# A change to a kernel

A Trainium2 kernel in raw Bass. Each change is traced through the code before it is run; then its result is given, and at the end why.

## The inputs

From the reference program:

~~~python
kernel_name = 'mk_flamingo_gated_d2_seqx_r8_06e8e5'
~~~

The reference program's inputs, by name, type and shape:

~~~text
x: float32 [32, 128, 128]
ctx_1024: float32 [32, 128, 128]
g_xattn: float32 [2]
g_ffn: float32 [2]
L0_xattn_Wq: float32 [128, 128]
L0_xattn_bq: float32 [128]
L0_xattn_Wk: float32 [128, 128]
L0_xattn_bk: float32 [128]
L0_xattn_Wv: float32 [128, 128]
L0_xattn_bv: float32 [128]
L0_xattn_Wo: float32 [128, 128]
L0_xattn_bo: float32 [128]
L0_ffn_Wg: float32 [128, 8]
L0_ffn_W1: float32 [8, 128, 256]
L0_ffn_W2: float32 [8, 256, 128]
L1_xattn_Wq: float32 [128, 128]
L1_xattn_Wkv: float32 [128, 256]
L1_ffn_gate_w: float32 [8, 128]
L1_ffn_w1: float32 [8, 128, 512]
L1_ffn_b1: float32 [8, 512]
L1_ffn_w2: float32 [8, 512, 128]
L1_ffn_b2: float32 [8, 128]
~~~

## The kernel

This version passes the check below. Parts that the changes do not touch are left out, as marked.

~~~python
from contextlib import ExitStack
import numpy as np
import concourse.bass as bass
from concourse import mybir
F32 = mybir.dt.float32
F16 = mybir.dt.float16
BF16 = mybir.dt.bfloat16
I32 = mybir.dt.int32
ALU = mybir.AluOpType
ACT = mybir.ActivationFunctionType
AX_X = mybir.AxisListType.X
P = 128
B = 32
D = 128
H = 16
HD = D // H
G = 4
J = 4
E = 8
T = B * P
PAIRS = B // 2
CAP = T // E
HID = (256, 512)
TILE = 256
TILES = (T // TILE + E - 1, 2 * T // TILE + E - 1)
BLOCKS = TILES[0] * (TILE // P)
REG = T + TILE
ROW = D + 4
PAD_ROW = 2 * T
LN_EPS = 1e-5
SHIFT = 16384.0
SCALE = (HD ** -0.5, D ** -0.5)
W1COLS = (HID[0], HID[1] + HID[1] // P)
WCOLS = (W1COLS[0] + HID[0], W1COLS[1] + HID[1] + D)
BITS = 2
CANDS = 2 ** BITS - 1
HIGH = 8
ROUNDS = 30 // BITS
LOW_BITS = BITS * (ROUNDS - HIGH)
GROUPS = ((0, 3), (3, 3), (6, 3), (9, 3), (12, 2), (14, 2))
NB = 6
# ... lines 42 to 98 left out
    return at, np.concatenate(cols, axis=1), rows, pads
def head(g, j):
    return 8 * (j // 2) + 2 * g + j % 2
class Chain:
    def __init__(self, engine, sem):
        self.engine, self.sem, self.before, self.n = engine, sem, 0, 0
    def mark(self, instruction):
        instruction.then_inc(self.sem, 1)
        self.n += 1
    def sync(self):
        self.engine.wait_ge(self.sem, self.before + self.n)
    def link(self, instruction):
        instruction.then_inc(self.sem, 1)
        self.n += 1
        self.engine.wait_ge(self.sem, self.before + self.n)
class Pair:
    def __init__(self, layer, quarter, r):
        self.r, self.u = r, r % 2
        self.n = quarter + (PAIRS // 4) * layer
        self.p = quarter * 4 + r
        self.g = self.n * 4 + r
        self.h = self.n * 2 + r // 2
        self.b = self.p * 2
class Group:
    def __init__(self, k):
        self.k, self.v = k, k % 2
        self.first, pairs = GROUPS[k]
        self.last = self.first + pairs - 1
        self.b, self.n = 2 * self.first, 2 * pairs
class Tile:
    def __init__(self, layer, i):
        self.i = i
        self.g = i + TILES[0] * layer
        self.u, self.t, self.f = self.g % 2, self.g % 3, self.g % 4
        self.banks = 1 + layer
        self.hb = TILES[0] * layer + i * self.banks
def program(nc, at, x_in, ctx_in, gates_in, wsq_in, wg_in, vec_in, w0_in, w1_in, const_in,
            rows_in, pads_in, out):
    normed = nc.dram_tensor("normed", [T, D], F32, kind="Internal").ap()
    xs = nc.dram_tensor("dispatched", [E * REG + E * TILE, ROW], F32, kind="Internal").ap()
    ys = [nc.dram_tensor(f"returned{k}", [rows, D], F32, kind="Internal").ap()
          for k, rows in enumerate((TILES[0] * TILE, PAD_ROW + T + 2 * E * TILE))]
    spread = nc.dram_tensor("spread", [2, 2, G, J, HD, 3, 2 * P], F16, kind="Internal").ap()
    with ExitStack() as ctx:
        ctx.enter_context(nc.allow_low_precision(reason="counts up to 32 are exact in bfloat16"))
        def sb(name, shape, dt=F32):
            return ctx.enter_context(nc.sbuf_tensor(name, shape, dt))
        X = sb("X", [P, T])
        N = sb("N", [P, B, ROW])
        QS_N2 = sb("QS_N2", [P, 8 * H * P], F16)
        N2 = QS_N2[:, 0:2 * B * D].bitcast(F32).rearrange("p (b d) -> p b d", b=B)
        CONST = sb("CONST", [P, const_in.shape[1]])
        GATES = sb("GATES", [P, 4])
        WSQ = sb("WSQ", [P, 7, D])
        WG = sb("WG", [P, 2, E])
        VEC = sb("VEC", [P, D + 3])
        LG = sb("LG", [P, B * E])
        BEFORE = sb("BEFORE", [P, P], BF16)
        ONES = sb("ONES", [P, P], BF16)
        SAME = sb("SAME", [P, P], BF16)
        ROWS = sb("ROWS", [P, 2 * B], I32)
        WALL = sb("WALL", [P, E * max(WCOLS)])
        CT = sb("CT", [P, 4, 2 * P])
        STATS = sb("STATS", [P, 2, 6])
        MV = sb("MV", [P, 2, 2, 2])
        EXPO = sb("EXPO", [P, 2])
        VE = sb("VE", [P, 2, 2])
        VE_N = sb("VE_N", [P, 2, 2])
        MINUS = sb("MINUS", [P, 2, 2])
        RSTD = sb("RSTD", [P, 2, 2])
        STATS_N = sb("STATS_N", [P, 2, 6])
        MV_N = sb("MV_N", [P, 2, 2, 2])
        RSTD_N = sb("RSTD_N", [P, 2, 2])
        OFFSET_N = sb("OFFSET_N", [P, 2, 2])
        BIAS = sb("BIAS", [P, D])
        XN = sb("XN", [P, 2, 2 * D])
        XT_HL_WR = sb("XT_HL_WR", [P, 3 * max(W1COLS)])
        XT = XT_HL_WR[:, 0:4 * D].rearrange("p (u n) -> p u n", u=2)
        HL = XT_HL_WR[:, 4 * D:12 * D].bitcast(F16).rearrange("p (u k n) -> p u k n", u=2, k=2)
        QS = QS_N2[:, 0:8 * H * P].rearrange("p (r h n) -> p r h n", r=4, h=H)
        KS = sb("KS", [P, 4, G, 2 * P], F16)
        VA = sb("VA", [P, 4, 2, H, 32])
        MX = sb("MX", [P, 2, 32])
        MH = sb("MH", [32, 2, 2, P], F16)
        PT = sb("PT", [P, 2, H, P])
        OT = sb("OT", [P, 4 * P])
        RC = sb("RC", [P, 2 * H])
        OK = sb("OK", [P, 2 * D])
        OKT = sb("OKT", [P, 2 * D])
        NT = sb("NT", [P, 2 * D])
        SHX = sb("SHX", [P, NB * E + NB])
        EXG = sb("EXG", [P, NB * E + NB])
        TOP = sb("TOP", [P, NB])
        SUMS = sb("SUMS", [P, NB])
        DEN = sb("DEN", [P, NB])
        M12 = sb("M12", [P, NB * E])
        CUM = sb("CUM", [P, NB * E])
        SH2 = sb("SH2", [P, NB * E])
        CHOICE = sb("CHOICE", [P, 2, NB * E])
        PLACED = sb("PLACED", [P, 2, NB * E])
        MASKG = sb("MASKG", [P, 2, 1 + NB, E], BF16)
        SHARE = sb("SHARE", [P, E], BF16)
        STARTF = sb("STARTF", [P, max(TILES)])
        PICK = sb("PICK", [P, 4, 2])
        PR = sb("PR", [P, B, E])
        RA = sb("RA", [P, E, B])
        RB = sb("RB", [P, E, B])
        RK = sb("RK", [P, E, B])
        RX = sb("RX", [P, 1 + E * B])
        W0 = sb("W0", [P, B])
        CUT = sb("CUT", [P, 2, B], I32)
        LIST = sb("LIST", [P, BLOCKS], I32)
        FIRST_IDS = sb("FIRST_IDS", [P, BLOCKS])
        MASK = sb("MASK", [P, E, B], BF16)
        SM = sb("SM", [P, 8, B])
        CN = sb("CN", [P, E], BF16)
        EX = sb("EX", [P, 8, E])
        PRT = PT[:, 0, 0:2, :].rearrange("p h q -> p (h q)")
        HITS = PT[:, 1, 0:2 * CANDS, :].rearrange("p h q -> p (h q)").rearrange("p (m n) -> p m n", m=CANDS)
        BITS_I = PT[:, 0, 2:4, :].rearrange("p h q -> p (h q)").bitcast(I32)
        LOW_I = PT[:, 0, 4:6, :].rearrange("p h q -> p (h q)").bitcast(I32)
        LOWS = PT[:, 0, 6:8, :].rearrange("p h q -> p (h q)")
        COUNT = sb("COUNT", [P, CANDS], BF16)
        CAND = sb("CAND", [P, CANDS])
        PRE = sb("PRE", [P, CANDS])
        PASSED = sb("PASSED", [P, CANDS])
        NPASS = sb("NPASS", [P, 1])
        FOUND = sb("FOUND", [P, 3], I32)
        THR = sb("THR", [P, E])
        SLOT = sb("SLOT", [P, 2, B], I32)
        NTM = max(TILES)
        TT = sb("TT", [P, 3, NTM, E])
        TV = sb("TV", [P, 4, NTM])
        TBL = sb("TBL", [P, 2, NTM], I32)
        CNTI = sb("CNTI", [P, E], I32)
        XG = PT[:, 0].rearrange("p h q -> p (h q)")[:, 0:6 * ROW].rearrange("p (u c w) -> p u c w", u=3, c=2)
        XGT = sb("XGT", [P, 2, TILE])
        META_ROW = sb("META_ROW", [P, 4, 2], I32)
        META_W = sb("META_W", [P, 4, 2])
        WR = XT_HL_WR[:, :].rearrange("p (u n) -> p u n", u=3)
        HT = sb("HT", [P, 2, HID[1] // P, TILE])
        YG = HT[:, :, :, :].rearrange("p u m n -> p (u m n)").rearrange("p (r c d) -> p r c d", r=8, c=2)
        POS = HT[:, :, :, :].rearrange("p u m n -> p (u m n)").bitcast(BF16).rearrange("p (b n) -> p b n", b=B)
        OWN = PT[:, 0, 8:16, :].rearrange("p h q -> p (h q)").bitcast(BF16)[:, 0:B * BLOCKS].rearrange("p (b n) -> p b n", b=B)
        IDS = PT[:, 1].rearrange("p h q -> p (h q)").bitcast(BF16)[:, 0:2 * B * BLOCKS].rearrange("p (b k n) -> p b k n", b=B, k=2)
        YS = PT[:, 1].rearrange("p h q -> p (h q)")[:, 0:8 * D].rearrange("p (u c d) -> p u c d", u=4, c=2)
        bank = [ctx.enter_context(nc.psum_tensor(f"bank{k}", [P, 512], F32)) for k in range(8)]
        ST, MB, PF, PG, PA, PO = bank[0:2], bank[2:4], bank[4], bank[5], bank[6], bank[7]
        (loaded, x_loaded, experts_loaded, cx0, cx1, x_stats, x_rstd, x_norm, front_t, front_kept, qk_done, hi_done, hl_done, v_done,
         v_kept, written0, written1, spread0, spread1, m_banks, m_read, m_t, m_split, shift0, shift1, s_banks, exp_done,
         av_done, av_kept, o_t, o_kept, ok_t, ok_kept, wo_done, x_new, x_bias, bias_done, n_stats, n_rstd, n_copied, n_t,
         n_kept, lg_done, lg_kept, dve_own, pool_own, act_own, set_dve, set_pool, shifted, exp_e, lows_cut, lows_ready, candidates, counted_act,
         mask_ready, own, ids_p, ids_b, positions, listed, list_ready, normed_kept, counted, ranked, tables_ready, scattered, pads, xg0, xg1, xg2, w_loaded, w_kept, meta,
         xg_t, xg_kept, h_done, gelu_done, y_done, y_kept, sc0, sc1, sc2, sc3, yl0, yl1, yl2, yl3, xa0, xa1, xa2, so0, so1, so2, so3, yg0, yg1, yg2, yg3, combined, stored,
         settled, g_shift, g_exp, g_mask, g_rank, g_read, g_sum, g_slot, g_weight) = (
            ctx.enter_context(nc.semaphore(n)) for n in """loaded x_loaded experts_loaded cx0 cx1 x_stats x_rstd x_norm front_t
            front_kept qk_done hi_done hl_done v_done v_kept written0 written1 spread0 spread1 m_banks m_read m_t m_split
            shift0 shift1 s_banks exp_done av_done av_kept o_t o_kept ok_t ok_kept wo_done x_new x_bias bias_done
            n_stats n_rstd n_copied n_t n_kept lg_done lg_kept dve_own pool_own act_own set_dve set_pool
            shifted exp_e lows_cut lows_ready candidates counted_act mask_ready own ids_p ids_b positions listed list_ready normed_kept counted ranked tables_ready scattered pads xg0 xg1 xg2 w_loaded w_kept
            meta xg_t xg_kept h_done gelu_done y_done y_kept sc0 sc1 sc2 sc3 yl0 yl1 yl2 yl3 xa0 xa1 xa2 so0 so1 so2 so3 yg0 yg1 yg2 yg3 combined stored settled
            g_shift g_exp g_mask g_rank g_read g_sum g_slot g_weight""".split())
        WRITTEN, SPREAD = (written0, written1), (spread0, spread1)
        SHF, CXS, XGS = (shift0, shift1), (cx0, cx1), (xg0, xg1, xg2)
        SC = (sc0, sc1, sc2, sc3)
        YL = (yl0, yl1, yl2, yl3)
        XA, SO, YGS = (xa0, xa1, xa2), (so0, so1, so2, so3), (yg0, yg1, yg2, yg3)
        def before(count):
            return max(count, 0) if isinstance(count, int) else count
        def settle(engine):
            engine.sem_inc(settled, 1)
        def const(name):
            a, b = at[name]
            return CONST[:, a:b]
        ident = const("ident")
        LOADS = 6
        FIRST = B // 4
        def pair_slots(layer, slot, entering=None):
            for p in range(-4, PAIRS + (3, 5)[layer]):
                if entering:
                    entering(p)
                slot(p, lambda d: Pair(layer, (p + d) // 4, (p + d) % 4) if 0 <= p + d < PAIRS else None)
        def group(layer, last):
            for k in range(len(GROUPS)):
                if layer == 1 and Group(k).last == last:
                    return Group(k)
        def tile_slots(layer, slot):
            n = TILES[layer]
            for i in range(-2, n + 1):
                slot(lambda d: Tile(layer, i + d) if 0 <= i + d < n else None)
        def await_rows(engine, a):
            if a.g < TILES[0]:
                engine.wait_ge(XA[a.t], 32 * (a.g // 3 + 1))
            else:
                engine.wait_ge(XGS[a.t], 16 * (a.g // 3 + 1 - len(range(a.t, TILES[0], 3))))
        def await_results(engine, a):
            turns, first = a.g // 4, len(range(a.f, TILES[0], 4))
            if turns > first:
                engine.wait_ge(SC[a.f], 32 * (turns - first))
            elif turns:
                engine.wait_ge(SO[a.f], 16 * turns)
        def batch(pair, c):
            return X[:, (pair.b + c) * D:(pair.b + c + 1) * D]
        def two(pair):
            return X[:, pair.b * D:(pair.b + 2) * D].rearrange("p (c d) -> p c d", c=2)
        block = ctx.enter_context(nc.Block())
        @block.sync
        def _(sp):
# ... lines 307 to 312 left out
            def padding(p):
                if p == 0:
                    sp.dma_start(xs[E * REG:, :], pads_in[E * TILE:, :]).then_inc(pads, 16)
            def matrices(p):
                if 2 <= p < 2 + E:
                    cols = slice((p - 2) * WCOLS[1], (p - 1) * WCOLS[1])
                    sp.dma_start(WALL[:, cols], w1_in[:, cols]).then_inc(w_loaded, 16)
            AHEAD = (PAIRS, PAIRS + 1)
            def context(n):
                sp.wait_ge(qk_done, before(n.g - 1) if n.g not in AHEAD else PAIRS)
                sp.wait_ge(v_done, before(n.g - 3))
                sp.dma_start(CT[:, n.r, :], ctx_in[:, n.b * P:(n.b + 2) * P]).then_inc(CXS[n.u], 16)
            def attention_slot(p, pair):
                if a := pair(0):
                    sp.wait_ge(m_split, a.g + 1)
# ... lines 328 to 344 left out
                    def write(part, queries, keys):
                        to = spread[f.u, 0, 0, 0, :, queries, :]
                        both = bass.AP(to.tensor, to.offset, [[row, P], [P * row + (keys - queries) * 2 * P, 2], [1, 2 * P]])
                        sp.dma_start(both, HL[:, f.u, part, :].rearrange("p (k n) -> p k n", k=2)).then_inc(WRITTEN[f.u], 16)
# ... lines 349 to 357 left out
            def first_experts():
                for i in range(TILES[0]):
                    a = Tile(0, i)
                    sp.wait_ge(y_kept, a.g + 1)
                    sp.dma_start(ys[0][i * TILE:(i + 1) * TILE, :].rearrange("(c p) d -> p c d", p=P), YS[:, a.f, :, :]).then_inc(SO[a.f], 16)
                for k in range(2):
                    context(Pair(1, 0, k))
            def second_experts():
                sp.wait_ge(tables_ready, 2)
                for e in range(E):
                    r = sp.value_load(CNTI[0:1, e:e + 1], min_val=0, max_val=T)
                    sp.dma_start(xs[bass.ds(r + e * REG, TILE), :],
                                 pads_in[e * TILE:(e + 1) * TILE, :]).then_inc(pads, 16)
                sp.wait_ge(pads, 16 * (1 + E))
                sp.wait_ge(scattered, 16 * B * 2)
                for i in range(TILES[1]):
                    a = Tile(1, i)
                    sp.wait_ge(xg_t, a.g - 2)
                    sp.wait_ge(meta, before(i - 2))
                    r = sp.value_load(TBL[0:1, 0, i:i + 1], min_val=0, max_val=E * REG + (E - 1) * TILE)
                    sp.dma_start(XG[:, a.t, :, :],
                                 xs[bass.ds(r, TILE), :].rearrange("(p c) w -> p c w", c=2)).then_inc(XGS[a.t], 16)
                for r in range(4):
                    sp.wait_ge(SC[r], 32 * len([g for g in range(TILES[0], TILES[0] + TILES[1]) if g % 4 == r]))
                for k in range(4):
                    b = slice(8 * k, 8 * k + 8)
                    y = ys[1].rearrange("(b p) d -> p b d", p=P)
                    sp.dma_start(N[:, b, 0:D], y[:, B + 8 * k:B + 8 * k + 8, :]).then_inc(YL[k], 16)
                    sp.dma_start(N2[:, b, 0:D], y[:, b, :]).then_inc(YL[k], 16)
# ... lines 387 to 390 left out
            for k in range(4):
                sp.wait_ge(combined, PAIRS + k + 1)
                sp.dma_start(out[8 * k:8 * k + 8].rearrange("b p d -> p b d"),
                             X[:, 8 * k * D:(8 * k + 8) * D].rearrange("p (b d) -> p b d", b=8)).then_inc(stored, 16)
            sp.wait_ge(stored, 64)
        @block.gpsimd
        def _(pool):
# ... lines 398 to 401 left out
            pool.wait_ge(set_pool, 2)
            for r in range(4):
                nc.gpsimd.memset(QS_N2[0:96, 2 * r * H * P:2 * (r + 1) * H * P].bitcast(F32), 0.0).then_inc(set_pool, 1)
                pool.wait_ge(set_pool, r + 3)
            pool.wait_ge(loaded, 16 * LOADS)
            def attention_slot(layer):
                def slot(p, pair):
                    n, a, z = pair(4), pair(0), pair(-2)
                    todo = stores(p) if layer == 1 else []
                    if layer == 1:
                        for ahead in (4, 5) if p == -4 else (5,):
                            if g := pair(ahead):
                                gather_results(g)
                    if layer == 1 and a and not group(1, p - 5):
                        for k, b in todo[0:1]:
                            dispatch(k, b)
                        todo = todo[1:]
                    if n:
                        pool.wait_ge(x_stats, n.g + 1)
                        pool.wait_ge(x_norm, before(n.g - 1))
                        chain.link(nc.gpsimd.tensor_scalar(out=VE[:, n.u, :], in0=MV[:, n.u, :, 1], scalar1=LN_EPS, scalar2=None, op0=ALU.add))
                        nc.gpsimd.tensor_tensor(out=RSTD[:, n.u, :], in0=VE[:, n.u, :], in1=EXPO[:, :], op=ALU.pow).then_inc(x_rstd, 1)
                    if n and layer == 0:
                        if n.p == 0:
                            pool.wait_ge(bias_done, 2)
                        pool.wait_ge(x_norm, n.g + 1)
                        nc.gpsimd.tensor_tensor(out=two(n), in0=two(n), in1=BIAS[:, :].unsqueeze(1).broadcast_to([P, 2, D]),
                                                op=ALU.add).then_inc(x_bias, 1)
                    if layer == 1 and a:
                        if d := group(1, p - 5):
                            pool.wait_ge(g_weight, d.k + 1)
                        for unit, (k, b) in zip((3, 4, 5, 6), todo):
                            pool.wait_ge(s_banks, 8 * a.g - 4 + unit + 1)
                            dispatch(k, b)
                    if layer == 1 and p == PAIRS + 1:
                        for k, b in todo[0:4]:
                            dispatch(k, b)
                        todo = todo[4:]
                    if z:
                        pool.wait_ge(n_stats, z.g + 1)
                        pool.wait_ge(n_copied, before(z.g - 1))
                        nc.gpsimd.tensor_scalar(out=MINUS[:, z.u, :], in0=MV_N[:, z.u, :, 0], scalar1=-1.0, scalar2=None, op0=ALU.mult)
                        chain.link(nc.gpsimd.tensor_scalar(out=VE_N[:, z.u, :], in0=MV_N[:, z.u, :, 1], scalar1=LN_EPS, scalar2=None, op0=ALU.add))
                        chain.link(nc.gpsimd.tensor_tensor(out=RSTD_N[:, z.u, :], in0=VE_N[:, z.u, :], in1=EXPO[:, :], op=ALU.pow))
                        nc.gpsimd.tensor_tensor(out=OFFSET_N[:, z.u, :], in0=MINUS[:, z.u, :], in1=RSTD_N[:, z.u, :],
                                                op=ALU.mult).then_inc(n_rstd, 1)
                    if not a:
                        if d := group(layer, p - 5):
                            pool.wait_ge(g_weight, d.k + 1)
                        for k, b in todo:
                            dispatch(k, b)
                return slot
            def gather_results(g):
                if g.p >= 8:
                    pool.wait_ge(combined, g.p - 7)
                for c in range(2):
                    pool.indirect_dma_start(YG[:, g.p % 8, c, :], None, ys[0][:, :],
                                            bass.IndirectOffsetOnAxis(ap=SLOT[:, 0, g.b + c:g.b + c + 1], axis=0)).then_inc(YGS[g.r], 16)
            def dispatch(k, b):
                pool.indirect_dma_start(xs[:, :], bass.IndirectOffsetOnAxis(ap=SLOT[:, k, b:b + 1], axis=0),
                                        N[:, b, :], None).then_inc(scattered, 16)
            def stores(p):
                todo = []
                for k in range(len(GROUPS)):
                    d = Group(k)
                    turn = p - d.last - 5
                    if turn in (0, 1, 2):
                        count = 2 * d.n
                        ends = (0, 2, 7, 12) if d.n == 6 else (0, count, count, count)
                        todo += [(i % 2, d.b + i // 2) for i in range(ends[turn], ends[turn + 1])]
                return todo
            def first_experts():
                pool.wait_ge(own, 1)
                nc.gpsimd.tensor_tensor(out=IDS[:, :, 1, :], in0=OWN[:, :, :], in1=const("batch").unsqueeze(2).broadcast_to([P, B, BLOCKS]),
                                        op=ALU.mult).then_inc(ids_b, 1)
                pool.wait_ge(normed_kept, 16 * PAIRS)
                pool.wait_ge(list_ready, 1)
                for i in range(TILES[0]):
                    a = Tile(0, i)
                    if a.g >= 3:
                        pool.wait_ge(xg_t, a.g - 2)
                    for c in range(2):
                        pool.indirect_dma_start(XG[:, a.t, c, 0:D], None, normed[:, :],
                                                bass.IndirectOffsetOnAxis(ap=LIST[:, 2 * i + c:2 * i + c + 1], axis=0)).then_inc(XA[a.t], 16)
                for r in range(4):
                    pool.wait_ge(SO[r], 16 * len(range(r, TILES[0], 4)))
            def second_experts():
                for i in range(TILES[1]):
                    a = Tile(1, i)
                    pool.wait_ge(y_kept, a.g + 1)
                    for c in range(2):
                        pool.indirect_dma_start(ys[1][:, :], bass.IndirectOffsetOnAxis(ap=META_ROW[:, a.f, c:c + 1], axis=0),
                                                YS[:, a.f, c, :], None).then_inc(SC[a.f], 16)
            pair_slots(0, attention_slot(0))
            first_experts()
            pair_slots(1, attention_slot(1))
            second_experts()
        @block.scalar
        def _(act):
# ... lines 501 to 508 left out
            def attention_slot(layer):
                def slot(p, pair):
                    r, f, a, b, z, y = pair(2), pair(3), pair(0), pair(-1), pair(-2), pair(-3)
                    def exponentials(x, i):
                        if x:
                            c, g = i // G, i % G
                            act.wait_ge(s_banks, 8 * x.g + i + 1)
                            if g == 0:
                                act.wait_ge(av_done, before(2 * x.g + c - 1))
                            nc.scalar.activation(PT[:, c, 4 * g:4 * g + 4, :].rearrange("p j q -> p (j q)"),
                                                 ST[i % 2][:, :], ACT.Exp, scale=SCALE[layer]).then_inc(exp_done, 1)
# ... lines 520 to 571 left out
            def values_of(a):
                blocks = VA[:, a.r, :, :, :].rearrange("p c h w -> p (c h w)").rearrange("p (k e w) -> p k e w", e=4, w=2 * HD)
                return blocks[:, :, 0:4:3, 0:HD]
            def expert_layer(layer):
# ... lines 576 to 588 left out
                def slot(tile):
                    if a := tile(1):
                        act.wait_ge(xg_t, a.g + 1)
                        act.wait_ge(h_done, before(Tile(layer, a.i - 2).hb + a.banks) if a.i >= 2 else a.hb - a.i * a.banks)
                        nc.scalar.activation(XGT[:, a.u, :], bank[4 + a.u][:, 0:TILE], ACT.Copy).then_inc(xg_kept, 1)
                    if a := tile(0):
                        act.wait_ge(y_done, before(a.g - 1))
                        if layer == 0:
                            act.wait_ge(h_done, a.hb + 1)
                            nc.scalar.activation(HT[:, a.u, 0:2, :].rearrange("p m n -> p (m n)"), bank[2 * a.u][:, :],
                                                 ACT.Gelu).then_inc(gelu_done, 1)
                        else:
                            for m in range(4):
                                if m % 2 == 0:
                                    act.wait_ge(h_done, a.hb + m // 2 + 1)
                                last = nc.scalar.activation(HT[:, a.u, m, :], bank[2 * a.u + m // 2][:, TILE * (m % 2):TILE * (m % 2) + TILE],
                                                            ACT.Gelu, bias=WR[:, a.t, HID[1] + m:HID[1] + m + 1])
                            last.then_inc(gelu_done, 1)
                tile_slots(layer, slot)
            for layer in range(2):
# ... lines 609 to 611 left out
        def _(pe):
# ... lines 613 to 616 left out
            def transpose(to, of, n=P):
                return nc.tensor.transpose(to, of, ident[0:n, 0:n])
            def attention_slot(layer):
                WQ, WK, WV = (WSQ[:, 4 * layer + k, :] for k in range(3))
                def slot(p, pair):
                    f, r, m, a, b, z, y = pair(3), pair(2), pair(1), pair(0), pair(-1), pair(-2), pair(-3)
                    def scores(x, i):
                        if x:
                            c, g = i // G, i % G
                            if i == 0:
                                pe.wait_ge(SHF[x.u], 32 * (x.h + 1))
                            pe.wait_ge(exp_done, before(8 * x.g + i - 1))
                            nc.tensor.matmul(ST[i % 2][:, :].rearrange("p (j q) -> p j q", j=J),
                                             KS[0:98, x.r, g, c * P:(c + 1) * P],
                                             QS[0:98, x.r, J * g:J * g + J, c * P:(c + 1) * P],
                                             start=True, stop=True).then_inc(s_banks, 1)
                    def scores_for_maxima(i):
                        if m:
                            c, g = i // G, i % G
                            if i == 0:
                                pe.wait_ge(SPREAD[m.u], 80 * (m.h + 1))
                            pe.wait_ge(m_read, before(8 * m.g + i - 1))
                            for j in range(J):
                                last = nc.tensor.matmul(MB[i % 2][:, j * P:(j + 1) * P],
                                                        QS[0:96, m.r, J * g + j, c * P:(c + 1) * P],
                                                        KS[0:96, m.r, g, c * P:(c + 1) * P], start=True, stop=True)
                            last.then_inc(m_banks, 1)
                    scores_for_maxima(0)
                    scores(b, 4)
                    if a:
                        pe.wait_ge(m_read, 8 * a.g + 8)
                        pe.wait_ge(hl_done, r.g + 1 if r else PAIRS * (layer + 1))
                        transpose(PG[0:32, 256:256 + P], MX[:, a.u, :]).then_inc(m_t, 1)
                    if f:
# ... lines 651 to 664 left out
                    if r:
                        pe.wait_ge(front_kept, f.g + 1 if f else r.g + 1)
                        pe.wait_ge(v_kept, r.g)
                        if y:
# ... lines 669 to 702 left out
                    if d := group(layer, p - 4):
                        pe.wait_ge(g_mask, d.k + 1)
                        pe.wait_ge(o_kept, z.g + 1 if z else 2 * PAIRS)
                        rank_group(d)
                    if z and layer == 0:
# ... lines 708 to 733 left out
                def rank_group(d):
                    n = d.n
                    to = PO[:, 0:n * E].rearrange("p (b e) -> p b e", e=E)
                    mask = MASKG[:, d.v, :, :]
                    nc.tensor.matmul(to, BEFORE[:, :], mask[:, 1:n + 1, :], start=True, stop=False)
                    nc.tensor.matmul(to, ONES[:, :], SHARE[:, :].unsqueeze(1).broadcast_to([P, n, E]), start=False, stop=False)
                    for k in range(n):
                        last = nc.tensor.matmul(to[:, k:, :], ONES[:, :],
                                                mask[:, k:k + 1, :].broadcast_to([P, n - k, E]), start=False, stop=(k == n - 1))
                    last.then_inc(g_rank, 1)
                def values(b, c):
                    pe.wait_ge(exp_done, 8 * b.g + 4 * c + 4)
                    if c == 0:
                        pe.wait_ge(v_kept, b.g + 1)
                        pe.wait_ge(av_kept, b.g)
                    for j in range(J):
                        for g in range(G):
                            last = nc.tensor.matmul(PA[32 * g:32 * g + 32, 256 * c + P * (j // 2):256 * c + P * (j // 2) + P],
                                                    VA[:, b.r, c, head(g, j), :], PT[:, c, J * g + j, :],
                                                    start=(j % 2 == 0), stop=(j % 2 == 1))
                    last.then_inc(av_done, 1)
                return slot
            def rank():
                nc.tensor.matmul(PF[:, 0:E * B], BEFORE[:, :], MASK[:, :, :].rearrange("p e b -> p (e b)"), start=True, stop=True)
                nc.tensor.matmul(PG[:, 0:E * B], ONES[:, :], MASK[:, :, :].rearrange("p e b -> p (e b)"), start=True,
                                 stop=True).then_inc(ranked, 1)
            def expert_layer(layer):
# ... lines 761 to 788 left out
                M = hid // P
                def slot(tile):
                    if a := tile(1):
                        await_rows(pe, a)
                        pe.wait_ge(xg_kept, before(a.g - 1))
                        for c in range(2):
                            last = transpose(bank[4 + a.u][:, c * P:(c + 1) * P], XG[:, a.t, c, 0:D])
                        last.then_inc(xg_t, 1)
                    if a := tile(0):
                        pe.wait_ge(xg_kept, a.g + 1)
                        pe.wait_ge(w_kept, a.g + 1)
                        pe.wait_ge(gelu_done, before(a.g - 1))
                        for m in range(M):
                            last = nc.tensor.matmul(bank[2 * a.u + m // 2][:, TILE * (m % 2):TILE * (m % 2) + TILE],
                                                    WR[:, a.t, m * P:(m + 1) * P], XGT[:, a.u, :], start=True, stop=True)
                            if m % 2:
                                last.then_inc(h_done, 1)
                    if a := tile(-1):
                        pe.wait_ge(gelu_done, a.g + 1)
                        pe.wait_ge(y_kept, before(a.g - 1))
                        r = pe.value_load(TBL[0:1, 1, a.i:a.i + 1], min_val=0, max_val=(E - 1) * WCOLS[layer])
                        for c in range(2):
                            for m in range(M):
                                last = nc.tensor.matmul(bank[6 + a.u][:, c * D:(c + 1) * D], HT[:, a.u, m, c * P:(c + 1) * P],
                                                        WALL[:, bass.ds(r + (W1COLS[layer] + m * D), D)], start=(m == 0), stop=(m == M - 1))
                        last.then_inc(y_done, 1)
                pe.wait_ge(tables_ready, layer + 1)
                tile_slots(layer, slot)
# ... lines 817 to 820 left out
        def _(dve):
            V = nc.vector
# ... lines 823 to 829 left out
            V.tensor_copy(BEFORE[:, :], const("before")).then_inc(set_dve, 1)
# ... lines 831 to 840 left out
            V.tensor_scalar(out=BIAS[:, :], in0=VEC[:, 0:D], scalar1=GATES[:, 0:1], scalar2=None,
                            op0=ALU.mult).then_inc(bias_done, 1)
            def stats(pair, tmp, mv):
                V.bn_stats(out=tmp[:, 0, :], in_=batch(pair, 0))
                link(V.bn_stats(out=tmp[:, 1, :], in_=batch(pair, 1)))
                V.bn_aggr(out=mv[:, 0, :], in_=tmp[:, 0, :])
                return V.bn_aggr(out=mv[:, 1, :], in_=tmp[:, 1, :])
            def choose(d, step):
# ... lines 849 to 855 left out
                if step == 0:
                    dve.wait_ge(lg_kept, PAIRS + d.last + 1)
                    mark(V.tensor_reduce(out=TOP[:, 0:n], in_=lg, op=ALU.max, axis=AX_X))
                if step == 1:
# ... lines 860 to 872 left out
                if step == 6:
                    V.tensor_reduce(out=SHX[:, w:w + n], in_=three(SH2), op=ALU.max, axis=AX_X).then_inc(g_shift, 1)
                if step == 7:
                    dve.wait_ge(g_shift, d.k + 1)
# ... lines 877 to 895 left out
                if step == 12:
                    dve.wait_ge(g_exp, d.k + 1)
                    dve.wait_ge(g_weight, d.k)
                    V.tensor_reduce(out=SUMS[:, 0:n], in_=three(EXG), op=ALU.add, axis=AX_X).then_inc(g_sum, 1)
                second = EXG[:, w:w + n]
                if step == 15:
# ... lines 902 to 909 left out
                if step == 19:
                    dve.wait_ge(g_slot, d.k + 1)
                    V.tensor_copy(N[:, d.b:d.b + n, D + 3], SLOT[:, 0, d.b:d.b + n]).then_inc(g_weight, 1)
                if step == 13:
                    dve.wait_ge(g_rank, d.k + 1)
                    V.tensor_tensor(out=PLACED[:, :, 0:w], in0=CHOICE[:, :, 0:w], in1=PO[:, 0:w].unsqueeze(1).broadcast_to([P, 2, w]),
                                    op=ALU.mult).then_inc(g_read, 1)
                if step == 14:
                    dve.wait_ge(g_read, d.k + 1)
                    V.tensor_reduce(out=SLOT[:, :, d.b:d.b + n], in_=PLACED[:, :, 0:w].rearrange("p k (b e) -> p k b e", e=E),
                                    op=ALU.add, axis=AX_X).then_inc(g_slot, 1)
            STEPS = ((0,), (1, 2), (3, 4), (5, 6), (7, 8, 9, 10), (11,), (13,), (14,))
            def attention_slot(layer):
                def slot(p, pair):
                    def routing(u):
                        if d := group(layer, p - 4):
                            for step in STEPS[u]:
                                choose(d, step)
                        if u == 4 and (d := group(layer, p - 5)):
                            for step in (12, 15, 16, 17, 18, 19):
                                choose(d, step)
                    m, a, b, z, f, n = pair(1), pair(0), pair(-1), pair(-2), pair(3), pair(4)
                    def maxima(i):
                        if m:
                            c, g = i // G, i % G
                            if i == 0:
                                dve.wait_ge(m_t, before(m.g - 1))
                            dve.wait_ge(m_banks, 8 * m.g + i + 1)
                            V.tensor_reduce(out=MX[:, m.u, 2 * J * g + c:2 * J * (g + 1):2],
                                            in_=MB[i % 2][:, :].rearrange("p (j k) -> p j k", j=J),
                                            op=ALU.max, axis=AX_X).then_inc(m_read, 1)
                    maxima(0)
                    if a:
                        dve.wait_ge(m_t, a.g + 1)
                        dve.wait_ge(SHF[a.u], 32 * a.h)
                        top = PG[0:32, 256:256 + P]
                        link(V.tensor_scalar(out=MH[:, a.u, 0, :], in0=top, scalar1=-1.0 / SHIFT, scalar2=None, op0=ALU.mult))
                        V.scalar_tensor_tensor(out=MH[:, a.u, 1, :], in0=top, scalar=-1.0 / SHIFT,
                                               in1=MH[:, a.u, 0, :], op0=ALU.mult, op1=ALU.subtract).then_inc(m_split, 1)
                    routing(0)
                    if n and layer == 1:
                        dve.wait_ge(YGS[n.r], 32 * (n.p // 4 + 1))
                        for c in range(2):
                            last = V.scalar_tensor_tensor(out=batch(n, c), in0=YG[:, n.p % 8, c, :], scalar=W0[:, n.b + c:n.b + c + 1],
                                                          in1=batch(n, c), op0=ALU.mult, op1=ALU.add)
                        last.then_inc(combined, 1)
                        dve.wait_ge(combined, n.p + 1)
                    maxima(1)
                    if n:
                        dve.wait_ge(x_norm, before(n.g - 1))
                        dve.wait_ge(x_stats, n.g)
# ... lines 961 to 1016 left out
            def over_b(x):
                return x.unsqueeze(2).broadcast_to([P, E, B])
            def over_e(x):
                return x.unsqueeze(1).broadcast_to([P, E, B])
            def by_row(x):
                return x.rearrange("p e b -> p b e")
            def tt(out, a, b, op):
                link(V.tensor_tensor(out=out, in0=a, in1=b, op=op))
            def ts(out, a, s1, op0, s2=None, op1=None):
                link(V.tensor_scalar(out=out, in0=a, scalar1=s1, scalar2=s2, op0=op0, **({"op1": op1} if op1 else {})))
            def reduce(out, a, op):
                link(V.tensor_reduce(out=out, in_=a, op=op, axis=AX_X))
# ... lines 1029 to 1033 left out
            def first_best(values, best):
                reduce(best, by_row(values), ALU.max)
                tt(rb, values, over_e(best), ALU.is_ge)
                tt(rb, rb, less, ALU.mult)
                reduce(sm[7], by_row(rb), ALU.min)
                V.tensor_tensor(out=mask, in0=less, in1=over_e(sm[7]), op=ALU.is_equal).then_inc(mask_ready, 1)
            def ranks(n):
                dve.wait_ge(ranked, n)
                link(V.tensor_tensor_scan(out=RX[:, 1:E * B], data0=PG[:, 0:E * B - 1], data1=const("segment")[:, 1:E * B],
                                          initial=0.0, op0=ALU.add, op1=ALU.mult))
                tt(rk.rearrange("p e b -> p (e b)"), RX[:, 0:E * B], PF[:, 0:E * B], ALU.add)
            def starts():
                steps = TT[:, 0, :, :].rearrange("p i e -> p (i e)")[:, 0:2 * E * E].rearrange("p (e k) -> p e k", e=E)
                tt(steps, ex[1].unsqueeze(2).broadcast_to([P, E, 2 * E]),
                   const("tile_steps").unsqueeze(1).broadcast_to([P, E, 2 * E]), ALU.is_gt)
                reduce(ex[2], steps, ALU.add)
                link(V.tensor_tensor_scan(out=ex[3], data0=const("segment8"), data1=ex[2], initial=0.0,
                                          op0=ALU.mult, op1=ALU.add))
                tt(ex[4], ex[3], ex[2], ALU.subtract)
# ... lines 1053 to 1057 left out
                def over_i(x):
                    return x.unsqueeze(1).broadcast_to([P, n, E])
# ... lines 1060 to 1086 left out
            def probabilities(layer):
                dve.wait_ge(lg_kept, PAIRS * (layer + 1))
                lg = LG[:, :].rearrange("p (b e) -> p b e", b=B)
                reduce(sm[0], lg, ALU.max)
                V.tensor_tensor(out=PR[:, :, :], in0=lg, in1=sm[0].unsqueeze(2).broadcast_to([P, B, E]),
                                op=ALU.subtract).then_inc(shifted, 1)
                dve.wait_ge(exp_e, layer + 1)
                reduce(sm[0], PR[:, :, :], ALU.add)
                link(V.reciprocal(sm[1], sm[0]))
                tt(PR[:, :, :], PR[:, :, :], sm[1].unsqueeze(2).broadcast_to([P, B, E]), ALU.mult)
            def route_by_experts():
# ... lines 1098 to 1138 left out
                tt(ra, pr, thr, ALU.is_gt)
                V.tensor_reduce(out=CN[:, :], in_=ra, op=ALU.add, axis=AX_X).then_inc(mask_ready, 1)
                ranks(1)
                ts(ex[0], PO[:, 0:E], -1.0, ALU.mult, float(CAP), ALU.add)
# ... lines 1143 to 1175 left out
            def expert_layer(layer):
                if layer == 0:
                    probabilities(layer)
                    dve.wait_ge(experts_loaded, 32)
                    dve.wait_ge(n_copied, PAIRS)
                    route_by_experts()
                    list_tokens()
# ... lines 1183 to 1190 left out
                def slot(tile):
                    if a := tile(2):
                        if a.i >= 3:
                            dve.wait_ge(gelu_done, a.g - 2)
                            dve.wait_ge(h_done, Tile(layer, a.i - 3).hb + a.banks)
                        r = dve.value_load(TBL[0:1, 1, a.i:a.i + 1], min_val=0, max_val=(E - 1) * W)
                        V.tensor_copy(WR[:, a.t, 0:W1COLS[layer]], WALL[:, bass.ds(r, W1COLS[layer])]).then_inc(w_kept, 1)
                    if (a := tile(1)) and layer == 1:
                        await_rows(dve, a)
                        await_results(dve, a)
                        dve.wait_ge(meta, a.i)
                        row = XG[:, a.t, :, :]
                        is_first, is_second, w1, w2 = (PICK[:, k, :] for k in range(4))
                        link(V.scalar_tensor_tensor(out=is_first, in0=row[:, :, D + 3], scalar=STARTF[:, a.i:a.i + 1],
                                                    in1=const("place"), op0=ALU.subtract, op1=ALU.is_equal))
                        V.tensor_tensor(out=w1, in0=is_first, in1=row[:, :, D + 1], op=ALU.mult)
                        link(V.tensor_scalar(out=is_second, in0=is_first, scalar1=-1.0, scalar2=1.0, op0=ALU.mult, op1=ALU.add))
                        V.scalar_tensor_tensor(out=META_ROW[:, a.f, :], in0=is_second, scalar=float(T), in1=row[:, :, D],
                                               op0=ALU.mult, op1=ALU.add)
                        link(V.tensor_tensor(out=w2, in0=is_second, in1=row[:, :, D + 2], op=ALU.mult))
                        V.tensor_tensor(out=META_W[:, a.f, :], in0=w1, in1=w2, op=ALU.add).then_inc(meta, 1)
                    if (a := tile(-1)) and layer == 0:
                        dve.wait_ge(y_done, a.g + 1)
                        await_results(dve, a)
                        V.tensor_copy(YS[:, a.f, :, :].rearrange("p c d -> p (c d)"), bank[6 + a.u][:, 0:2 * D]).then_inc(y_kept, 1)
                    if (a := tile(-1)) and layer == 1:
                        dve.wait_ge(y_done, a.g + 1)
                        dve.wait_ge(meta, a.i + 1)
                        y = bank[6 + a.u][:, 0:2 * D].rearrange("p (c d) -> p c d", c=2)
                        r = dve.value_load(TBL[0:1, 1, a.i:a.i + 1], min_val=0, max_val=(E - 1) * W)
                        link(V.tensor_tensor(out=YS[:, a.f, :, :], in0=y,
                                             in1=WALL[:, bass.ds(r + (W - D), D)].unsqueeze(1).broadcast_to([P, 2, D]), op=ALU.add))
                        for c in range(2):
                            last = V.tensor_scalar(out=YS[:, a.f, c, :], in0=YS[:, a.f, c, :], scalar1=META_W[:, a.f, c:c + 1],
                                                   scalar2=None, op0=ALU.mult)
                        last.then_inc(y_kept, 1)
                tile_slots(layer, slot)
            def combine(k):
                rows = slice(8 * k, 8 * k + 8)
                x = X[:, 8 * k * D:(8 * k + 8) * D].rearrange("p (b d) -> p b d", b=8)
                dve.wait_ge(YL[k], 32)
                link(V.tensor_tensor(out=N2[:, rows, 0:D], in0=N2[:, rows, 0:D], in1=N[:, rows, 0:D], op=ALU.add))
                V.scalar_tensor_tensor(out=x, in0=N2[:, rows, 0:D], scalar=GATES[:, 3:4], in1=x, op0=ALU.mult, op1=ALU.add).then_inc(combined, 1)
            def rest_of_x(p):
                if p == 0:
                    dve.wait_ge(x_loaded, 16)
# ... lines 1237 to 1242 left out
def kernel(x, ctx_1024, g_xattn, g_ffn, L0_xattn_Wq, L0_xattn_bq, L0_xattn_Wk, L0_xattn_bk, L0_xattn_Wv, L0_xattn_bv,
# ... lines 1244 to 1255 left out
    def first(w1):
        return np.transpose(np.asarray(w1), (1, 0, 2))
    def second(w2):
        e, hid, _ = w2.shape
        return np.transpose(np.asarray(w2).reshape(e, hid // P, P, D), (2, 0, 1, 3)).reshape(P, e, hid // P * D)
# ... lines 1261 to 1274 left out
    args = [nc.dram_tensor(f"in_{n}", a.shape, mybir.dt.from_np(a.dtype), kind="ExternalInput").ap() for n, a in arrays.items()]
    out = nc.dram_tensor("out", (B, P, D), F32, kind="ExternalOutput").ap()
# ... lines 1277 to 1280 left out
~~~

## The check

Each version is built for the chip and then run in the instruction-level simulator with its race detector on. The run must end, and the outputs must be finite and agree with the reference within bounds. A version can fail by a data race, a semaphore race, a deadlock, NaN or inf, wrong values, a read of memory that it has not written, or a refusal by the build. The simulator fills memory that was never written with NaN and refuses most reads of bytes that still belong to an earlier tile.

## Change 1, to the kernel above

~~~diff
--- before.py
+++ after.py
@@ -249,20 +249,21 @@
          av_done, av_kept, o_t, o_kept, ok_t, ok_kept, wo_done, x_new, x_bias, bias_done, n_stats, n_rstd, n_copied, n_t,
          n_kept, lg_done, lg_kept, dve_own, pool_own, act_own, set_dve, set_pool, shifted, exp_e, lows_cut, lows_ready, candidates, counted_act,
          mask_ready, own, ids_p, ids_b, positions, listed, list_ready, normed_kept, counted, ranked, tables_ready, scattered, pads, xg0, xg1, xg2, w_loaded, w_kept, meta,
-         xg_t, xg_kept, h_done, gelu_done, y_done, y_kept, sc0, sc1, sc2, sc3, yl0, yl1, yl2, yl3, xa0, xa1, xa2, so0, so1, so2, so3, yg0, yg1, yg2, yg3, combined, stored,
+         xg_t, xg_kept, h_done, gelu_done, y_done, y_kept, sc0, sc1, sc2, sc3, yl0, yl1, yl2, yl3, xa0, xa1, xa2, so0, so1, so2, so3, yg0, yg1, yg2, yg3, yg4, yg5, yg6, yg7, combined, stored,
          settled, g_shift, g_exp, g_mask, g_rank, g_read, g_sum, g_slot, g_weight) = (
             ctx.enter_context(nc.semaphore(n)) for n in """loaded x_loaded experts_loaded cx0 cx1 x_stats x_rstd x_norm front_t
             front_kept qk_done hi_done hl_done v_done v_kept written0 written1 spread0 spread1 m_banks m_read m_t m_split
             shift0 shift1 s_banks exp_done av_done av_kept o_t o_kept ok_t ok_kept wo_done x_new x_bias bias_done
             n_stats n_rstd n_copied n_t n_kept lg_done lg_kept dve_own pool_own act_own set_dve set_pool
             shifted exp_e lows_cut lows_ready candidates counted_act mask_ready own ids_p ids_b positions listed list_ready normed_kept counted ranked tables_ready scattered pads xg0 xg1 xg2 w_loaded w_kept
-            meta xg_t xg_kept h_done gelu_done y_done y_kept sc0 sc1 sc2 sc3 yl0 yl1 yl2 yl3 xa0 xa1 xa2 so0 so1 so2 so3 yg0 yg1 yg2 yg3 combined stored settled
+            meta xg_t xg_kept h_done gelu_done y_done y_kept sc0 sc1 sc2 sc3 yl0 yl1 yl2 yl3 xa0 xa1 xa2 so0 so1 so2 so3 yg0 yg1 yg2 yg3 yg4 yg5 yg6 yg7 combined stored settled
             g_shift g_exp g_mask g_rank g_read g_sum g_slot g_weight""".split())
         WRITTEN, SPREAD = (written0, written1), (spread0, spread1)
         SHF, CXS, XGS = (shift0, shift1), (cx0, cx1), (xg0, xg1, xg2)
         SC = (sc0, sc1, sc2, sc3)
         YL = (yl0, yl1, yl2, yl3)
-        XA, SO, YGS = (xa0, xa1, xa2), (so0, so1, so2, so3), (yg0, yg1, yg2, yg3)
+        XA, SO = (xa0, xa1, xa2), (so0, so1, so2, so3)
+        YGS = (yg0, yg1, yg2, yg3, yg4, yg5, yg6, yg7)
         def before(count):
             return max(count, 0) if isinstance(count, int) else count
         def settle(engine):
@@ -408,10 +409,6 @@
                 def slot(p, pair):
                     n, a, z = pair(4), pair(0), pair(-2)
                     todo = stores(p) if layer == 1 else []
-                    if layer == 1:
-                        for ahead in (4, 5) if p == -4 else (5,):
-                            if g := pair(ahead):
-                                gather_results(g)
                     if layer == 1 and a and not group(1, p - 5):
                         for k, b in todo[0:1]:
                             dispatch(k, b)
@@ -427,6 +424,9 @@
                         pool.wait_ge(x_norm, n.g + 1)
                         nc.gpsimd.tensor_tensor(out=two(n), in0=two(n), in1=BIAS[:, :].unsqueeze(1).broadcast_to([P, 2, D]),
                                                 op=ALU.add).then_inc(x_bias, 1)
+                    if layer == 1:
+                        for k in range(2 * p + 9, min(2 * p + 11, PAIRS)):
+                            gather_results(Pair(1, k // 4, k % 4))
                     if layer == 1 and a:
                         if d := group(1, p - 5):
                             pool.wait_ge(g_weight, d.k + 1)
@@ -456,7 +456,7 @@
                     pool.wait_ge(combined, g.p - 7)
                 for c in range(2):
                     pool.indirect_dma_start(YG[:, g.p % 8, c, :], None, ys[0][:, :],
-                                            bass.IndirectOffsetOnAxis(ap=SLOT[:, 0, g.b + c:g.b + c + 1], axis=0)).then_inc(YGS[g.r], 16)
+                                            bass.IndirectOffsetOnAxis(ap=SLOT[:, 0, g.b + c:g.b + c + 1], axis=0)).then_inc(YGS[g.p % 8], 16)
             def dispatch(k, b):
                 pool.indirect_dma_start(xs[:, :], bass.IndirectOffsetOnAxis(ap=SLOT[:, k, b:b + 1], axis=0),
                                         N[:, b, :], None).then_inc(scattered, 16)
@@ -485,6 +485,7 @@
                                                 bass.IndirectOffsetOnAxis(ap=LIST[:, 2 * i + c:2 * i + c + 1], axis=0)).then_inc(XA[a.t], 16)
                 for r in range(4):
                     pool.wait_ge(SO[r], 16 * len(range(r, TILES[0], 4)))
+                gather_results(Pair(1, 0, 0))
             def second_experts():
                 for i in range(TILES[1]):
                     a = Tile(1, i)
@@ -948,7 +949,7 @@
                                                in1=MH[:, a.u, 0, :], op0=ALU.mult, op1=ALU.subtract).then_inc(m_split, 1)
                     routing(0)
                     if n and layer == 1:
-                        dve.wait_ge(YGS[n.r], 32 * (n.p // 4 + 1))
+                        dve.wait_ge(YGS[n.p % 8], 32 * (n.p // 8 + 1))
                         for c in range(2):
                             last = V.scalar_tensor_tensor(out=batch(n, c), in0=YG[:, n.p % 8, c, :], scalar=W0[:, n.b + c:n.b + c + 1],
                                                           in1=batch(n, c), op0=ALU.mult, op1=ALU.add)
~~~

### Trace

**Step 1. The hunks, in order.**
- Names: `yg4` to `yg7` join the tuple and the string; `YGS` becomes an 8-tuple.
- Pool slot, first part: the block gathering pair(4) and pair(5) at p == -4, and pair(5) at other slots, is removed.
- Pool slot, later: for layer 1, `for k in range(2 * p + 9, min(2 * p + 11, PAIRS))` gathers `Pair(1, k // 4, k % 4)`. It stands after the RSTD pow and before the second dispatch part.
- `gather_results`: the increment goes to `YGS[g.p % 8]` instead of `YGS[g.r]`.
- `first_experts` on Pool: `gather_results(Pair(1, 0, 0))` follows the SO waits.
- Vector slot: the wait becomes `YGS[n.p % 8]` at `32 * (n.p // 8 + 1)`.
- Buffers touched: YG (which lies over HT), SLOT, ys[0]; semaphores YGS and combined.

**Step 2. Do names and objects still pair up?** In the tuple the order is `yg3, yg4, yg5, yg6, yg7, combined, stored`, then `settled`. The string has `yg3 yg4 yg5 yg6 yg7 combined stored settled`. The orders match, so no later semaphore shifts. The count by rows is 9 + 14 + 14 + 12 + 24 + 7, giving 80; then sc 4, yl 4, xa 3, so 4, yg 8, giving 103; then combined, stored, settled and eight g_ names, giving 114. The Trainium skill's overview gives 256 semaphores per NeuronCore, of which some are reserved; four more fit. SBUF does not grow.

**Step 3. Is each pair gathered exactly once?** Pair 0 comes from `first_experts`. At p = -4 the range is range(1, 3): pairs 1 and 2. At p = -3: 3, 4. At p = -2: 5, 6. At p = -1: 7, 8. At p = 0: 9, 10. At p = 1: 11, 12. At p = 2: 13, 14. At p = 3: range(15, 16), so 15 only. At p = 4: range(17, 16), empty. All sixteen appear once. `Pair(1, k // 4, k % 4)` gives p = k and b = 2k, the same object that the `pair` lambda would build. The loop is not under `if n`, but for p from -4 to 3 n exists anyway.

**Step 4. Semaphore values on YGS.** Each pair posts two DMAs of 16 on `YGS[p % 8]`, hence 32. Pair 0 brings yg0 to 32 and the Vector engine waits 32 * (0 // 8 + 1) = 32. Pair 7 does the same on yg7. Pair 8 brings yg0 to 64 and the wait is 64. Pair 15 brings yg7 to 64 with wait 64.

Can pair 8's increments fill pair 0's wait? The skill's DMA page warns of that for two in-flight DMAs on one semaphore. Pair 8's gather is preceded by `pool.wait_ge(combined, g.p - 7)`, that is combined >= 1. That increment is posted by the Vector engine after its own wait of yg0 at 32. Likewise pair 15 waits combined >= 8, posted after yg7's wait. With only r % 4 semaphores, pairs 1 and 5 could now be in flight together on yg1; the split into eight removes exactly that. Within a pair, the two DMAs share a semaphore, but the wait is for both totals. Closed.

**Step 5. Can Pool stall for ever on combined?** At slot p Pool has already passed `pool.wait_ge(x_stats, n.g + 1)` for n = pair p + 4. The printed Vector code combines pair n before the slot's `x_stats` wait and stats work, with `dve.wait_ge(combined, n.p + 1)` between, though the stats instructions themselves are in left-out lines.
- p = -1, pair 8: combined >= 1, pair 0, Vector slot -4.
- p = 0, pair 10: combined >= 3, pair 2, Vector slot -2.
- p = 2, pair 14: combined >= 7, pair 6, Vector slot 2, the same slot.
- p = 3, pair 15: combined >= 8, pair 7, Vector slot 3, the same slot.

For the tight ones, the Vector engine's combine of pair 7 in slot 3 needs yg7 at 32, whose gather Pool issued at p = -1. Nothing in that part waits for a gather Pool has yet to issue. No cycle from this side.

**Step 6. Can the Vector engine stall on a gather placed later in Pool's slot?** Vector slot p needs pair p + 4. Slot -4 needs pair 0, issued at the end of `first_experts`, before any x_stats wait of layer 1. Slot -3 needs pair 1, issued in Pool slot -4. Before it Pool waits for x_stats of pair 0, which follows Vector slot -4's combine, and `x_norm` at n.g - 1 = 15, which is layer 0 work. Slot -2 needs pair 2, also issued in slot -4. Slot 0 needs pair 4, issued in slot -3; slot 4 needs pair 8, issued in slot -1; slot 11 needs pair 15, issued in slot 3. The gather always comes in an earlier Pool slot. The moved position after the RSTD pow therefore closes no circle. The first dispatch part cannot intervene at these slots: group 0 has last = 2, so `turn = p - d.last - 5` reaches 0 only at p = 7.

**Step 7. Are the bytes of YG free when written earlier?** YG is `HT` viewed as 8 x 2 x 128, 2048 floats, all of HT. The old code wrote slots 0 and 1 at p = -4; now slots 1 and 2 are written there, then 3 and 4 at -3. HT's last layer 0 users are the Gelu writes and the second matmul's reads. Matmul completion leads to `y_done`, then `y_kept`, then SP's store, and Pool waits for all of `SO[r]`. These waits stand before pair 0's gather, hence before every gather. The POS view was used for the token list; its exact uses are left out (list_tokens among them), but Pool waits for `list_ready` and the PE's expert matmuls, which complete in program order, come after its use there. Rewriting a slot for pairs 8 to 15 waits for the matching combined value, whose increment sits on the second of the two Vector instructions; the same wait guarded that reuse before, and the Vector queue is strict FIFO.

**Step 8. Source data: ys[0] and SLOT.** ys[0] is fully stored once the four SO waits pass: each waits 16 * len(range(r, TILES[0], 4)), all stores of that semaphore. Pair 0's gather is written after that loop, outside it. SLOT for layer 0 is written by the Vector engine in routing whose lines are left out; the first old gather, at the head of slot -4, had no intervening wait after `first_experts`, so pair 0's read moves past none.

Does layer 1 routing overwrite SLOT while a gather still reads it? Group 0 covers pairs 0 to 2 and step 14 runs at p = last + 4 = 6. By then the Vector engine has waited for pairs up to 10. Group 5 has last = 15, so its write comes at p = 19, long after pair 15's wait in slot 11. Closed by the changed YGS wait.

**Step 9. Engine rules and later reuse.** The gathers remain indirect DMAs on the GpSimd queue between DRAM and SBUF, with unchanged access patterns. More can be in flight, up to eight pairs or 16 DMAs; the skill does not give a number of DMAs that the ring refuses, and the same queue already carries runs of dispatches. Layer 1's Gelu writes to HT come after the attention slots, and all gathers are now issued earlier than before. Hidden uses of YGS cannot be excluded from the left-out lines, but none is printed.

**Step 10. Weighing.** No fault was met. The riskiest access is the gather of pair 8 into YG slot 0 with yg0 reused; `pool.wait_ge(combined, g.p - 7)` together with the wait at `32 * (n.p // 8 + 1)` closes it. The other risk, a circular wait at p = 3, closes because pair 7 was gathered at p = -1. The forecast is a pass.

Verdict before the run: it passes the check (chance of passing: 93 in 100).

### Result

The version passed the check. It also gave the right result on a Trainium2 chip.

## Why change 1 passed

A near version failed with a semaphore race:

~~~text
SemaphoreRace: DVE (I-13511) waits for semaphore $195 yg0 >= 64, which can be met by Pool (I-2017) (incremented it to 48), Pool (I-2020) (incremented it to 64) and also by Pool (I-2052) (incremented it to 80), Pool (I-2055) (incremented it to 96): on hardware the wait may pass after either.
~~~

From that version to this one (the hunks that bear on the fault; 2 others are left out):

~~~diff
--- before.py
+++ after.py
@@ -263,5 +263,6 @@
         SC = (sc0, sc1, sc2, sc3)
         YL = (yl0, yl1, yl2, yl3)
-        XA, SO, YGS = (xa0, xa1, xa2), (so0, so1, so2, so3), (yg0, yg1, yg2, yg3)
+        XA, SO = (xa0, xa1, xa2), (so0, so1, so2, so3)
+        YGS = (yg0, yg1, yg2, yg3, yg4, yg5, yg6, yg7)
         def before(count):
             return max(count, 0) if isinstance(count, int) else count
@@ -456,5 +457,5 @@
                 for c in range(2):
                     pool.indirect_dma_start(YG[:, g.p % 8, c, :], None, ys[0][:, :],
-                                            bass.IndirectOffsetOnAxis(ap=SLOT[:, 0, g.b + c:g.b + c + 1], axis=0)).then_inc(YGS[g.r], 16)
+                                            bass.IndirectOffsetOnAxis(ap=SLOT[:, 0, g.b + c:g.b + c + 1], axis=0)).then_inc(YGS[g.p % 8], 16)
             def dispatch(k, b):
                 pool.indirect_dma_start(xs[:, :], bass.IndirectOffsetOnAxis(ap=SLOT[:, k, b:b + 1], axis=0),
@@ -949,5 +950,5 @@
                     routing(0)
                     if n and layer == 1:
-                        dve.wait_ge(YGS[n.r], 32 * (n.p // 4 + 1))
+                        dve.wait_ge(YGS[n.p % 8], 32 * (n.p // 8 + 1))
                         for c in range(2):
                             last = V.scalar_tensor_tensor(out=batch(n, c), in0=YG[:, n.p % 8, c, :], scalar=W0[:, n.b + c:n.b + c + 1],
~~~

The change issues two gathers per Pool slot, so at p = -1 Pool issues pairs 7 and 8. Pair 8 waits only for `combined` >= 1, which frees YG slot 0 from pair 0. Pool has also passed the `x_stats` wait for pair 3, so pair 4, which the Vector engine takes in slot 0, may be uncombined.

In the near version pairs 4 and 8 both increment yg0. Pair 4 brings it to 48 and 64, pair 8 to 80 and 96, as the message says of I-2017, I-2020, I-2052 and I-2055; the message names no pairs, but the counts fix them. The wait for 64 could thus pass on a mixture. The rule is the message's, and the DMA page gives a remedy: one semaphore per in-flight slot.

Here the gather increments `YGS[g.p % 8]` and the wait reads `YGS[n.p % 8]` at `32 * (n.p // 8 + 1)`. Pair 4 owns yg4. Only pairs eight apart share a semaphore, and `pool.wait_ge(combined, g.p - 7)` already orders them: pair 8 starts after pair 0's wait at 32 was met and its data used. The same wait protects YG's bytes.

In the passing kernel four semaphores sufficed because pair 8 was gathered at p = 3, after the `x_stats` wait of pair 6, hence after pair 4 was combined. The chip run also gave the right result.

The trace in hindsight. The forecast was right. Step 4 decided it: sharers of a semaphore are eight apart and ordered by `combined`.

Step 4 is false in "pairs 1 and 5 could now be in flight together on yg1". Pair 5 is issued at p = -2, after Pool's `x_stats` wait for pair 2, and pair 1 is combined in Vector slot -3. The first overlap is pairs 4 and 8 on yg0.

Step 9 is false in "all gathers are now issued earlier than before". Pair 1 stays in slot -4 but moves from its head to after the pow; pair 0 keeps its place in Pool's order.

Steps 5 and 7 lean partly on left-out lines for `x_stats` and the POS readers. The pass supports both for this run, and it settles for this run step 9's doubt about DMAs in flight.

To carry over. When DMAs are issued further ahead, find for each semaphore the next transfer that increments it and that the earlier transfer's wait does not count, and check that its increments are ordered after that wait was met, or after the increments which that wait counts. A guard on buffer reuse orders a transfer only after the earlier user of its buffer slot and the pairs before that one, here eight or more pairs back; a semaphore shared by pairs four apart needs more.
